# A change to a kernel

A Trainium2 kernel in Tile for eight cores. Each change is traced through the code before it is run; then its result is given, and at the end why.

## The inputs

From the reference program:

~~~python
kernel_name = 'mk_sandwich_d1_jaxref_r4_043234'
_drawn_inputs = setup_float32
def setup_float32(seed: int=0):
    np.random.seed(seed)
    _w = jnp.asarray
    def _L0_attn_setup():
        import jax, jax.numpy as jnp
        import numpy as np
        D_MODEL = 256
        N_HEADS = 32
        HEAD_DIM = D_MODEL // N_HEADS
        EPS = 1e-05
        key = jax.random.key(0)
        ks = jax.random.split(key, 6)
        B, S = (2, 512)
        scale = 1.0 / np.sqrt(D_MODEL)
        return {'x': jax.random.normal(ks[0], (B, S, D_MODEL), dtype=jnp.float32), 'Wqkv_w': jax.random.normal(ks[1], (3 * D_MODEL, D_MODEL), dtype=jnp.float32) * scale, 'Wqkv_b': jax.random.normal(ks[2], (3 * D_MODEL,), dtype=jnp.float32) * 0.01, 'gn_w': jnp.ones((D_MODEL,), dtype=jnp.float32), 'gn_b': jnp.zeros((D_MODEL,), dtype=jnp.float32), 'out_w': jax.random.normal(ks[3], (D_MODEL, D_MODEL), dtype=jnp.float32) * scale, 'out_b': jax.random.normal(ks[4], (D_MODEL,), dtype=jnp.float32) * 0.01}
    _L0_attn_in = _L0_attn_setup()
    def _L0_ffn_setup():
        import jax, jax.numpy as jnp
        import numpy as np
        TOP_K = 2
        def _ffn(x, gw, uw, dw):
            return jax.nn.silu(x @ gw.T) * (x @ uw.T) @ dw.T
        key = jax.random.key(0)
        ks = jax.random.split(key, 8)
        w = lambda k, shape: jax.random.normal(k, shape, jnp.float32) * 0.02
        return dict(x=jax.random.normal(ks[0], (4, 512, 256), jnp.float32), gate_w=w(ks[1], (8, 256)), expert_gate=w(ks[2], (8, 704, 256)), expert_up=w(ks[3], (8, 704, 256)), expert_down=w(ks[4], (8, 256, 704)), shared_gate=w(ks[5], (704, 256)), shared_up=w(ks[6], (704, 256)), shared_down=w(ks[7], (256, 704)))
    _L0_ffn_in = _L0_ffn_setup()
    _d = {'L0_attn_x': _L0_attn_in['x'], 'L0_attn_Wqkv_w': _L0_attn_in['Wqkv_w'], 'L0_attn_Wqkv_b': _L0_attn_in['Wqkv_b'], 'L0_attn_gn_w': _L0_attn_in['gn_w'], 'L0_attn_gn_b': _L0_attn_in['gn_b'], 'L0_attn_out_w': _L0_attn_in['out_w'], 'L0_attn_out_b': _L0_attn_in['out_b'], 'L0_ffn_gate_w': _L0_ffn_in['gate_w'], 'L0_ffn_expert_gate': _L0_ffn_in['expert_gate'], 'L0_ffn_expert_up': _L0_ffn_in['expert_up'], 'L0_ffn_expert_down': _L0_ffn_in['expert_down'], 'L0_ffn_shared_gate': _L0_ffn_in['shared_gate'], 'L0_ffn_shared_up': _L0_ffn_in['shared_up'], 'L0_ffn_shared_down': _L0_ffn_in['shared_down']}
    _x0 = _d['L0_attn_x']
    _d['L0_attn_x'] = jax.random.normal(jax.random.fold_in(jax.random.key(0), 1), (8, 512, 256), dtype=_x0.dtype)
    del _x0
    return _d
def setup_float32(seed=0):
    import zlib
    import numpy as np
    out = dict(_drawn_inputs(seed))
    spreads = {'L0_attn_gn_w': (1.0, 0.2), 'L0_attn_gn_b': (0.0, 0.1)}
    factors = {}
    for name, (base, spread) in spreads.items():
        noise = np.random.default_rng([zlib.crc32(name.encode()), seed]).standard_normal(out[name].shape)
        drawn = base * np.exp(spread * noise) if base else spread * noise
        out[name] = jnp.asarray(drawn.astype(out[name].dtype))
    for name, factor in factors.items():
        out[name] = (out[name] * factor).astype(out[name].dtype)
    return out
def setup_inputs():
    return {k: jnp.asarray(v).astype(jnp.bfloat16) for k, v in setup_float32(0).items()}
~~~

## The kernel

This version passes the check below.

~~~python
from concourse import mybir
import concourse.bass as bass
from concourse.libnrt import PhysicalAddress, get_dma_mask_from_physical, logical_to_physical_core_id
F32 = mybir.dt.float32
F16 = mybir.dt.float16
BF = mybir.dt.bfloat16
ALU = mybir.AluOpType
AF = mybir.ActivationFunctionType
AX = mybir.AxisListType
ENG = mybir.EngineType
NE = 8
R1 = 32
R2 = 64
HB = 2 * R1
C = 2 * HB + R2
NS = 4
FT = 6
EPS = 1e-5
def input_shard_spec():
    return {"L0_attn_x": (("core_a", "core_b", "hbm"), None, None)}
def kernel(tc, ins, outs):
    nc = tc.nc
    out = outs[0]
    x = ins["L0_attn_x"]
    G8 = [list(range(8))]
    V, S, PE, GP, SP = nc.vector, nc.scalar, nc.tensor, nc.gpsimd, nc.sync
    with tc.sbuf_pool(name="cst", bufs=1) as cst, tc.sbuf_pool(name="wrk", bufs=1) as wrk, \
            tc.sbuf_pool(name="rot", bufs=2) as rot, tc.psum_pool(name="ps", bufs=4) as ps:
        def bank(dt=F32, n=512, name="b", tag="b"):
            return ps.tile([128, n], dt, name=name, tag=tag)
        xs = wrk.tile([128, 4, 256], BF, name="xs")
        for i, q in ((0, SP), (1, S)):
            q.dma_start(out=xs[:, 2 * i:2 * i + 2, :],
                        in_=x[0, 256 * i:256 * i + 256, :].rearrange("(n p) d -> p n d", p=128))
        wqkvT = cst.tile([128, 2, 768], BF, name="wqkvT")
        SP.dma_start_transpose(out=wqkvT[:], in_=ins["L0_attn_Wqkv_w"][:, :])
        bkv = cst.tile([1, 512], BF, name="bkv")
        SP.dma_start(out=bkv[:], in_=ins["L0_attn_Wqkv_b"][256:768].unsqueeze(0))
        bkvb = cst.tile([128, 512], BF, name="bkvb")
        SP.dma_start(out=bkvb[:], in_=ins["L0_attn_Wqkv_b"][256:768].unsqueeze(0).broadcast_to([128, 512]))
        bq = cst.tile([128, 2], BF, name="bq")
        SP.dma_start(out=bq[:], in_=ins["L0_attn_Wqkv_b"][0:256].rearrange("(b p) -> p b", p=128),
                     allow_slow_non_contiguous=True)
        woT = cst.tile([128, 2, 256], BF, name="woT")
        SP.dma_start_transpose(out=woT[:], in_=ins["L0_attn_out_w"][:, :])
        wgus = cst.tile([128, 2, 2, 704], BF, name="wgus")
        SP.dma_start_transpose(out=wgus[:, :, 0, :], in_=ins["L0_ffn_shared_gate"][:, :])
        SP.dma_start_transpose(out=wgus[:, :, 1, :], in_=ins["L0_ffn_shared_up"][:, :])
        wds = cst.tile([128, FT, 256], BF, name="wds")
        SP.dma_start_transpose(out=wds[:, 0:5, :], in_=ins["L0_ffn_shared_down"][:, 0:640])
        SP.dma_start_transpose(out=wds[:, 5:6, :], in_=ins["L0_ffn_shared_down"][:, 576:704])
        eg = ins["L0_ffn_expert_gate"][:, :, :].rearrange("e f d -> (e f) d")
        eu = ins["L0_ffn_expert_up"][:, :, :].rearrange("e f d -> (e f) d")
        ed = ins["L0_ffn_expert_down"][:, :, :].rearrange("e d f -> (e d) f")
        wgu = cst.tile([128, 2, 2, NE * 704], BF, name="wgu")
        wd = cst.tile([128, 5, NE * 256], BF, name="wd")
        wdl = cst.tile([128, 1, NE * 256], BF, name="wdl")
        for q in range(4):
            t = slice(1408 * q, 1408 * q + 1408)
            SP.dma_start_transpose(out=wgu[:, :, 0, t], in_=eg[t, :])
            SP.dma_start_transpose(out=wgu[:, :, 1, t], in_=eu[t, :])
            if q == 0:
                SP.dma_start_transpose(out=wdl[:], in_=ed[:, 576:704])
            SP.dma_start_transpose(out=wd[:, :, 512 * q:512 * q + 512], in_=ed[512 * q:512 * q + 512, 0:640])
        zer = cst.tile([128, 512], BF, name="zer")
        V.memset(zer[:], 0.0)
        junk = cst.tile([128, 4], F32, name="junk")
        epst = cst.tile([128, 1], F32, name="epst")
        V.memset(epst[:], EPS)
        S.activation(junk[:, 0:1], epst[:], AF.Sqrt)
        nhalf = cst.tile([128, 2], F32, name="nhalf")
        V.memset(nhalf[:], -0.5)
        one1 = cst.tile([1, 128], BF, name="one1")
        V.memset(one1[:], 1.0)
        warm = bank(name="warm")
        for _ in range(9):
            PE.matmul(warm[:], lhsT=zer[:, 0:128], rhs=zer[:], start=True, stop=True)
        idn = cst.tile([128, 128], F16, name="idn")
        GP.memset(idn[:], 0.0)
        GP.affine_select(out=idn[:], in_=idn[:], compare_op=ALU.not_equal, fill=1.0, base=0,
                         pattern=[[-1, 128]], channel_multiplier=1)
        idb = cst.tile([128, 128], BF, name="idb")
        GP.tensor_copy(idb[:], idn[:])
        bd = cst.tile([128, 16, 8], F32, name="bd")
        GP.memset(bd[:], 0.125)
        GP.affine_select(out=bd[:], in_=bd[:], compare_op=ALU.is_ge, fill=0.0, base=0,
                         pattern=[[-8, 16], [0, 8]], channel_multiplier=1)
        GP.affine_select(out=bd[:], in_=bd[:], compare_op=ALU.is_ge, fill=0.0, base=7,
                         pattern=[[8, 16], [0, 8]], channel_multiplier=-1)
        bdf = bd[:].rearrange("p a b -> p (a b)")
        bm = cst.tile([128, 128], F32, name="bm")
        GP.tensor_scalar(bm[:], bdf, 8.0, None, ALU.mult)
        ones = cst.tile([128, 128], F16, name="ones")
        GP.memset(ones[:], 1.0)
        tri = cst.tile([128, 128], F16, name="tri")
        GP.affine_select(out=tri[:], in_=ones[:], compare_op=ALU.is_ge, fill=0.0, base=0,
                         pattern=[[1, 128]], channel_multiplier=-1)
        iot = cst.tile([128, R2, 32], F16, name="iot")
        GP.iota(iot[:], pattern=[[1, R2], [0, 32]], base=1, channel_multiplier=0, allow_small_or_imprecise_dtypes=True)
        io8 = cst.tile([128, 8], F32, name="io8")
        GP.iota(io8[:], pattern=[[1, 8]], base=0, channel_multiplier=0, allow_small_or_imprecise_dtypes=True)
        gnw = cst.tile([128, 2], BF, name="gnw")
        gnb = cst.tile([128, 2], BF, name="gnb")
        for t, src in ((gnw, ins["L0_attn_gn_w"][:]), (gnb, ins["L0_attn_gn_b"][:])):
            GP.dma_start(out=t[:], in_=src.rearrange("(b p) -> p b", p=128), allow_slow_non_contiguous=True)
        ob = cst.tile([1, 256], BF, name="ob")
        GP.dma_start(out=ob[:], in_=ins["L0_attn_out_b"][:].unsqueeze(0))
        gw8 = cst.tile([8, 256], BF, name="gw8")
        GP.dma_start(out=gw8[:], in_=ins["L0_ffn_gate_w"][:, :])
        hs = wrk.tile([128, FT, 512], BF, name="hs")
        GP.memset(hs[0:64, 5, :], 0.0)
        hC, hA = [], []
        for e in range(4):
            for l, n, nm in ((hC, C, "hC"), (hA, C - HB, "hA")):
                t = wrk.tile([128, FT, n], BF, name=nm + str(e))
                GP.memset(t[0:64, 5, :], 0.0)
                l.append(t)
        hB = wrk.tile([128, FT, 2, NE - NS, R1], BF, name="hB")
        GP.memset(hB[0:64, 5], 0.0)
        def after(first, then, why):
            tc.add_manual_dep(first.ins, then.ins.name, mybir.DependencyInfo(
                mybir.DependencyClass.NoSync, mybir.DependencyReason.DATA), reason=why)
        wmix = cst.tile([128, NE, 2, 128], BF, name="wmix")
        wmixs = cst.tile([128, 2, 128], BF, name="wmixs")
        def mix(e, behind=None):
            a, off, t = (wgus, 0, wmixs[:]) if e == NE else (wgu, 704 * e, wmix[:, e])
            ins_ = GP.tensor_copy(t.rearrange("p k (g f) -> p k g f", g=2), a[:, :, :, off + 640:off + 704])
            if behind is not None:
                after(ins_, behind, "pool order")
        last = {}
        def ln_stats(src, i, st, mv):
            last["bn"] = V.bn_stats(st[:, i, :], src)
            return V.bn_aggr(mv[:, i, :], st[:, i, :])
        def rstd_of(mv, rs):
            S.activation(rs, mv, AF.Sqrt, bias=epst[:])
            V.reciprocal(rs, rs)
        def rstd_pool(mv, rs):
            GP.tensor_scalar(rs, mv, EPS, None, ALU.add)
            return GP.tensor_tensor(rs, rs, nhalf[:, 0:mv.shape[1]], ALU.pow)
        def half(i):
            return slice(2 * i, 2 * i + 2)
        def transposed(dst, src, hh, evac):
            tr_ = []
            p = bank(F16, 1024, "pT")
            pv = p[:, 0:512].rearrange("p (k t) -> p k t", k=2)
            for i in range(2):
                for k in range(2):
                    tr_.append(PE.transpose(pv[:, k, 128 * i:128 * i + 128],
                                            src[:, 2 * hh + i, 128 * k:128 * k + 128], idn[:]))
            evac(dst[:, :, 256 * hh:256 * hh + 256], pv)
            return tr_
        st1 = wrk.tile([128, 4, 6], F32, name="st1")
        mv1 = wrk.tile([128, 4, 2], F32, name="mv1")
        rs1 = wrk.tile([128, 4], F32, name="rs1")
        xn = wrk.tile([128, 4, 256], F16, name="xn")
        xnT = wrk.tile([128, 2, 512], F16, name="xnT")
        for hh in range(2):
            for i in range(2 * hh, 2 * hh + 2):
                ln_stats(xs[:, i, :], i, st1, mv1)
                rstd_of(mv1[:, i, 1:2], rs1[:, i:i + 1])
                V.tensor_scalar(xn[:, i, :], xs[:, i, :], mv1[:, i, 0:1], rs1[:, i:i + 1], ALU.subtract, ALU.mult)
            tr = transposed(xnT, xn, hh, V.tensor_copy if hh else S.copy)[-1]
        kv = wrk.tile([128, 4, 512], BF, name="kv")
        for i in range(4):
            p = bank(tag="f")
            if i % 2:
                after(PE.matmul(p[:], lhsT=one1[:], rhs=bkv[:], start=True, stop=False), tr, "bias behind the transposes")
            for k in range(2):
                PE.matmul(p[:], lhsT=xnT[:, k, 128 * i:128 * i + 128], rhs=wqkvT[:, k, 256:768],
                          start=(k == 0 and i % 2 == 0), stop=(k == 1))
            if i % 2:
                S.copy(kv[:, i, :], p[:])
            else:
                V.tensor_tensor(kv[:, i, :], p[:], bkvb[:], ALU.add)
        qT = wrk.tile([128, 2, 512], BF, name="qT")
        for b in range(2):
            p = bank()
            for k in range(2):
                PE.matmul(p[:], lhsT=wqkvT[:, k, 128 * b:128 * b + 128], rhs=xnT[:, k, :],
                          start=(k == 0), stop=(k == 1))
            S.activation(qT[:, b, :], p[:], AF.Identity, bias=bq[:, b:b + 1])
        M = wrk.tile([128, 2, 128], BF, name="M")
        for b in range(2):
            p = bank()
            for i in range(4):
                PE.matmul(p[:, 0:128], lhsT=kv[:, i, 128 * b:128 * b + 128],
                          rhs=kv[:, i, 256 + 128 * b:256 + 128 * b + 128], start=(i == 0), stop=(i == 3))
            V.tensor_tensor(M[:, b, :], p[:, 0:128], bm[:], ALU.mult)
        st2 = wrk.tile([128, 2, 6], F32, name="st2")
        mv2 = wrk.tile([128, 2, 3], F32, name="mv2")
        gn = wrk.tile([128, 2, 3], F32, name="gn")
        gv = wrk.tile([128, 2], F32, name="gv")
        gsc = wrk.tile([128, 2], F32, name="gsc")
        gbi = wrk.tile([128, 2], F32, name="gbi")
        pc = []
        for b in range(2):
            p = bank(name="ctx", tag="f")
            PE.matmul(p[:], lhsT=M[:, b, :], rhs=qT[:, b, :], start=True, stop=True)
            pc.append(p)
        po = [bank(name="po") for _ in range(4)]
        for p in po:
            PE.matmul(p[:, 0:256], lhsT=one1[:], rhs=ob[:], start=True, stop=False)
        pg = bank(name="pgn", tag="f")
        for b in range(2):
            V.bn_stats(st2[:, b, :], pc[b][:])
            V.bn_aggr(mv2[:, b, 0:2], st2[:, b, :])
            V.scalar_tensor_tensor(mv2[:, b, 1:2], mv2[:, b, 0:1], mv2[:, b, 0:1], mv2[:, b, 1:2], ALU.mult, ALU.add)
            GP.tensor_scalar(mv2[:, b, 2:3], mv2[:, b, 0:1], -1.0, None, ALU.mult)
        PE.matmul(pg[:, 0:6], lhsT=bdf, rhs=mv2[:].rearrange("p b c -> p (b c)"), start=True, stop=True)
        V.tensor_copy(gn[:].rearrange("p b c -> p (b c)"), pg[:, 0:6])
        for b in range(2):
            c = slice(b, b + 1)
            V.scalar_tensor_tensor(gv[:, c], gn[:, b, 0:1], gn[:, b, 2:3], gn[:, b, 1:2], ALU.mult, ALU.add)
        V.tensor_scalar(gv[:], gv[:], 0.0, None, ALU.max)
        rstd_of(gv[:], gv[:])
        V.tensor_tensor(gsc[:], gv[:], gnw[:], ALU.mult)
        for b in range(2):
            c = slice(b, b + 1)
            V.scalar_tensor_tensor(gbi[:, c], gn[:, b, 2:3], gsc[:, c], gnb[:, c], ALU.mult, ALU.add)
        gT = wrk.tile([128, 2, 512], F16, name="gT")
        for hh in range(2):
            t = slice(256 * hh, 256 * hh + 256)
            S.activation(gT[:, 0, t], pc[0][:, t], AF.Identity, bias=gbi[:, 0:1], scale=gsc[:, 0:1])
            V.tensor_scalar(gT[:, 1, t], pc[1][:, t], gsc[:, 1:2], gbi[:, 1:2], ALU.mult, ALU.add)
        st3 = wrk.tile([128, 4, 6], F32, name="st3")
        mv3 = wrk.tile([128, 4, 2], F32, name="mv3")
        rs3 = wrk.tile([128, 4], F32, name="rs3")
        x1 = wrk.tile([128, 4, 256], F32, name="x1")
        st4 = wrk.tile([128, 4, 6], F32, name="st4")
        mv4 = wrk.tile([128, 4, 2], F32, name="mv4")
        rs4 = wrk.tile([128, 4], F32, name="rs4")
        x2 = wrk.tile([128, 4, 256], F16, name="x2")
        for i in range(4):
            p = po[i]
            for b in range(2):
                PE.matmul(p[:, 0:256], lhsT=gT[:, b, 128 * i:128 * i + 128], rhs=woT[:, b, :],
                          start=False, stop=(b == 1))
        x2T = wrk.tile([128, 2, 512], F16, name="x2T")
        big = wrk.tile([128, 256], F32, name="big")
        bigq = wrk.tile([128, 256], BF, name="bigq")
        warm3 = bank(name="warm3", tag="f")
        sm3 = wrk.tile([128, 4], F32, name="sm3")
        nm3 = wrk.tile([128, 4], F32, name="nm3")
        for hh in range(2):
            for i in range(2 * hh, 2 * hh + 2):
                c = slice(i, i + 1)
                if hh == 0:
                    ln_stats(po[i][:, 0:256], i, st3, mv3)
                    act = S.activation(rs3[:, c], mv3[:, i, 1:2], AF.Sqrt, bias=epst[:])
                    V.reciprocal(rs3[:, c], rs3[:, c])
                else:
                    after(S.activation(big[:], po[i][:, 0:256], AF.Identity, accum_out=sm3[:, c]), act,
                          "second half behind the first on the scalar engine")
                    GP.tensor_scalar(nm3[:, c], sm3[:, c], -1.0 / 4096, None, ALU.mult)
                    S.activation(bigq[:] if i == 2 else big[:], po[i][:, 0:256], AF.Square, bias=nm3[:, c], scale=1.0 / 16,
                                 accum_out=mv3[:, i, 1:2])
                    rstd_pool(mv3[:, i, 1:2], rs3[:, c])
                    if i == 2:
                        for _ in range(11):
                            PE.matmul(warm3[:, 0:256], lhsT=bigq[:, 0:128], rhs=bigq[:], start=True, stop=True)
                ins_ = V.scalar_tensor_tensor(x1[:, i, :], po[i][:, 0:256], rs3[:, c], xs[:, i, :], ALU.mult, ALU.add)
                if hh:
                    after(ins_, dve, "second half behind the first on the vector engine")
                agg = ln_stats(x1[:, i, :], i, st4, mv4)
                if hh == 0:
                    sq4 = S.activation(rs4[:, c], mv4[:, i, 1:2], AF.Sqrt, bias=epst[:])
                    V.reciprocal(rs4[:, c], rs4[:, c])
                else:
                    pow4 = rstd_pool(mv4[:, i, 1:2], rs4[:, c])
                for j in (i,) if hh == 0 else (2, 3) if i == 3 else ():
                    ins_ = V.tensor_scalar(x2[:, j, :], x1[:, j, :], mv4[:, j, 0:1], rs4[:, j:j + 1],
                                           ALU.subtract, ALU.mult)
                    if hh:
                        after(ins_, agg, "statistics first")
            dve = ins_
            tr2 = transposed(x2T, x2, hh, V.tensor_copy)
        GP.tensor_scalar(mv3[:, 2:4, 0], nm3[:, 2:4], -16.0, None, ALU.mult)
        silu0 = S.activation(junk[:, 1:2], epst[:], AF.Silu)
        after(silu0, sq4, "one table switch")
        gT8 = cst.tile([128, 2, 8], BF, name="gT8")
        pgt = bank(BF, 1024, "pgt")
        for k in range(2):
            PE.transpose(pgt[:, 8 * k:8 * k + 8], gw8[:, 128 * k:128 * k + 128], idb[0:8, 0:8])
        V.tensor_copy(gT8[:].rearrange("p a b -> p (a b)"), pgt[:, 0:16])
        pl = bank(name="pl")
        for i in range(4):
            for k in range(2):
                PE.matmul(pl[:, 8 * i:8 * i + 8], lhsT=x2T[:, k, 128 * i:128 * i + 128], rhs=gT8[:, k, :],
                          start=(k == 0), stop=(k == 1))
        lg = wrk.tile([128, 4, 8], F32, name="lg")
        V.tensor_copy(lg[:].rearrange("p a b -> p (a b)"), pl[:, 0:32])
        mx = wrk.tile([128, 4, 8], F32, name="mx")
        mi = wrk.tile([128, 4, 8], mybir.dt.uint32, name="mi")
        for i in range(4):
            V.max(mx[:, i, :], lg[:, i, :])
            V.max_index(mi[:, i, :], mx[:, i, :], lg[:, i, :])
        mif = wrk.tile([128, 4, 2], F32, name="mif")
        V.tensor_copy(mif[:], mi[:, :, 0:2])
        mk = wrk.tile([128, 4, 8], F16, name="mk")
        mk2 = wrk.tile([128, 4, 8], F16, name="mk2")
        i8b = io8[:].unsqueeze(1).broadcast_to([128, 4, 8])
        V.tensor_tensor(mk[:], i8b, mif[:, :, 0:1].broadcast_to([128, 4, 8]), ALU.is_equal)
        V.tensor_tensor(mk2[:], i8b, mif[:, :, 1:2].broadcast_to([128, 4, 8]), ALU.is_equal)
        V.tensor_tensor(mk[:], mk[:], mk2[:], ALU.add)
        pr = bank(name="pr")
        prv = pr[:, 0:32].rearrange("p (a b) -> p a b", a=4)
        PE.matmul(prv, lhsT=tri[:], rhs=mk[:], start=True, stop=True)
        rm = wrk.tile([128, 4, 8], F16, name="rm")
        V.tensor_tensor(rm[:], prv, mk[:], ALU.mult)
        mo = wrk.tile([128, 4, 8], F16, name="mo")
        V.tensor_scalar(mo[:], rm[:], R1 + 0.5, None, ALU.is_gt)
        pr2 = bank(name="pr2")
        pv2 = pr2[:, 0:32].rearrange("p (a b) -> p a b", a=4)
        PE.matmul(pv2, lhsT=tri[:], rhs=mo[:], start=True, stop=False)
        for j in range(3):
            PE.matmul(pv2[:, j + 1:4, :], lhsT=ones[:], rhs=mo[:, j:j + 1, :].broadcast_to([128, 3 - j, 8]),
                      start=False, stop=(j == 2))
        P1 = wrk.tile([128, R1, 4, NE], F16, name="P1")
        V.tensor_tensor(P1[:].rearrange("p r i e -> p r (i e)"), iot[:, 0:R1, :],
                        rm[:].rearrange("p i e -> p (i e)").unsqueeze(1).broadcast_to([128, R1, 32]), ALU.is_equal)
        pm = wrk.tile([128, 4, 8], F16, name="pm")
        V.tensor_tensor(pm[:], pv2, mo[:], ALU.mult)
        P2 = wrk.tile([128, R2, 4, NE], F16, name="P2")
        p2_built = V.tensor_tensor(P2[:].rearrange("p r i e -> p r (i e)"), iot[:],
                        pm[:].rearrange("p i e -> p (i e)").unsqueeze(1).broadcast_to([128, R2, 32]), ALU.is_equal)
        full = wrk.tile([128, 1], mybir.dt.int32, name="full")
        V.tensor_reduce(full[96:128, :], pv2[96:128, 3, :], AX.X, ALU.max)
        f5 = wrk.tile([128, 4, 256], F32, name="f5")
        drop = wrk.tile([128, 4, 8], F32, name="drop")
        xg = wrk.tile([128, 2, 3, NE, HB], F16, name="xg")
        def dispatch1(hh):
            for k in range(2):
                p = bank()
                for j in range(2):
                    i = 2 * hh + j
                    PE.matmul(p[:, 256 * j:256 * j + 256].rearrange("p (r e) -> p r e", e=NE),
                              lhsT=x2[:, i, 128 * k:128 * k + 128], rhs=P1[:, :, i, :], start=True, stop=True)
                (S.copy if k else V.tensor_copy)(xg[:, k, 1 - hh].rearrange("p e s -> p s e"),
                                                 p[:].rearrange("p (s e) -> p s e", e=NE))
        dispatch1(0)
        dispatch1(1)
        for k in range(2):
            p = bank()
            for i in range(4):
                PE.matmul(p[:].rearrange("p (r e) -> p r e", e=NE), lhsT=x2[:, i, 128 * k:128 * k + 128],
                          rhs=P2[:, :, i, :], start=(i == 0), stop=(i == 3))
            (S.copy if k else V.tensor_copy)(xg[:, k, 2].rearrange("p e r -> p r e"),
                                             p[:].rearrange("p (r e) -> p r e", e=NE))
        pool_last = [None]
        loaded = {}
        def behind_load(ins_, eng):
            if eng in loaded:
                after(ins_, loaded.pop(eng), "the count is loaded early")
            return ins_
        def gate_up(a, off, mx_, xk, n, h, pool_mult=False, ordered=True, tag="f"):
            per = 512 // n
            def mm(o, k, g, j):
                behind_load(PE.matmul(shaped(o), lhsT=a[:, k, g, off + 128 * j:off + 128 * j + 128], rhs=xk(k),
                                      start=(k == 0), stop=(k == 1)), ENG.PE)
            def shaped(o):
                return o if len(xk(0).shape) == 2 else o.rearrange("p (a b) -> p a b", b=HB)
            def mixed(o):
                for k in range(2):
                    last["mm"] = PE.matmul(shaped(o), lhsT=mx_[:, k, :], rhs=xk(k), start=(k == 0), stop=(k == 1))
            groups = [list(range(j, min(j + per, 5))) for j in range(0, 5, per)]
            for js in groups:
                m = len(js)
                pgp, pup = bank(name="pg", tag=tag), bank(name="pu", tag=tag)
                for g, pp in ((0, pgp), (1, pup)):
                    for jj, j in enumerate(js):
                        for k in range(2):
                            mm(pp[:, jj * n:jj * n + n], k, g, j)
                tail = m < per
                if tail:
                    mixed(pgp[:, m * n:m * n + n])
                w = (m + tail) * n
                sl = rot.tile([128, 512], BF, name="sl", bufs=3) if ordered else kv[:, js[0] % 4]
                act_ = S.activation(sl[:, 0:w], pgp[:, 0:w], AF.Silu)
                behind_load(act_, ENG.Activation)
                last["silu"] = act_
                if ordered:
                    after(act_, silu0, "one table switch")
                up, mult = pup, V.tensor_tensor
                if pool_mult:
                    up, mult = rot.tile([128, 512], BF, name="su", bufs=3), GP.tensor_tensor
                    S.copy(up[:, 0:m * n], pup[:, 0:m * n])
                pool_last[0] = mult(h[:, js[0]:js[0] + m, :], sl[:, 0:m * n].rearrange("p (a b) -> p a b", a=m),
                     up[:, 0:m * n].rearrange("p (a b) -> p a b", a=m), ALU.mult)
                if pool_mult:
                    after(pool_last[0], pow4, "pool order")
                else:
                    behind_load(pool_last[0], ENG.DVE)
                if tail:
                    last["mult"] = V.tensor_tensor(h[64:128, 5, :], sl[0:64, m * n:w], pgp[64:128, m * n:w], ALU.mult)
        def wdown(e, f):
            return wdl[:, 0, 256 * e:256 * e + 256] if f == 5 else wd[:, f, 256 * e:256 * e + 256]
        ysh = wrk.tile([128, 4, 256], BF, name="ysh")
        mix(NE)
        for hh in range(2):
            t = slice(256 * hh, 256 * hh + 256)
            gate_up(wgus, 0, wmixs, lambda k: x2T[:, k, t], 256, hs[:, :, t], True)
            if hh == 0:
                for t_ in tr2:
                    after(t_, last["mm"], "the first half's matmuls first")
            if hh == 1:
                mix(0, pool_last[0])
                mix(1, pool_last[0])
                mix(2, pool_last[0])
                mix(3, pool_last[0])
        def down_shared(i):
            p = bank()
            for f in range(FT):
                PE.matmul(p[:, 0:256], lhsT=hs[:, f, 128 * i:128 * i + 128], rhs=wds[:, f, :],
                          start=(f == 0), stop=(f == FT - 1))
            return p[:, 0:256]
        for i in range(4):
            (S.copy if i % 2 else V.tensor_copy)(ysh[:, i, :], down_shared(i))
        ex = wrk.tile([128, 4, 8], F32, name="ex")
        en = wrk.tile([128, 4, 8], F32, name="en")
        V.tensor_tensor(ex[:], lg[:], mx[:, :, 0:1].broadcast_to([128, 4, 8]), ALU.subtract)
        S.activation(ex[:], ex[:], AF.Tanh, scale=0.5)
        V.tensor_scalar(en[:], ex[:], -1.0, 1.0, ALU.mult, ALU.add)
        V.reciprocal(en[:], en[:])
        V.tensor_scalar(ex[:], ex[:], 1.0, None, ALU.add)
        V.tensor_tensor(ex[:], ex[:], en[:], ALU.mult)
        Z = wrk.tile([128, 4], F32, name="Z")
        Z2 = wrk.tile([128, 4], F32, name="Z2")
        V.tensor_reduce(Z[:], ex[:], AX.X, ALU.add)
        V.tensor_tensor(ex[:], ex[:], mk[:], ALU.mult)
        V.tensor_reduce(Z2[:], ex[:], AX.X, ALU.add)
        V.scalar_tensor_tensor(Z2[:], Z[:], 1e-20, Z2[:], ALU.mult, ALU.add)
        V.reciprocal(Z2[:], Z2[:])
        w = wrk.tile([128, 4, 8], F16, name="w")
        V.tensor_tensor(w[:], ex[:], Z2[:].unsqueeze(2).broadcast_to([128, 4, 8]), ALU.mult)
        Wz = wrk.tile([128, 4, NE - NS, R1], F16, name="Wz")
        W1 = wrk.tile([128, NS, 4, R1], F16, name="W1")
        W2 = wrk.tile([128, 4, NE, R2], F16, name="W2")
        T1 = wrk.tile([128, NS, 128], F16, name="T1")
        Tz = wrk.tile([128, 4, 128], F16, name="Tz")
        T2 = wrk.tile([128, 16, 128], F16, name="T2")
        for i in range(4):
            for o, es in ((W1[:, :, (i + 2) % 4, :], slice(0, NS)), (Wz[:, i], slice(NS, NE))):
                ins_ = GP.tensor_tensor(o, P1[:, :, i, es].rearrange("p r e -> p e r"),
                                        w[:, i, es].unsqueeze(2).broadcast_to([128, es.stop - es.start, R1]), ALU.mult)
        mix(4, ins_)
        mix(5, ins_)
        SP.dma_start_transpose(out=T1[:], in_=W1[:].rearrange("p e i r -> p (e i r)"))
        SP.dma_start_transpose(out=Tz[:], in_=Wz[:].rearrange("p i e r -> p (i e r)"))
        for hh in range(2):
            t = slice(2 * hh, 2 * hh + 2)
            ins_ = GP.tensor_tensor(W2[:, t], P2[:, :, t, :].rearrange("p r i e -> p i e r"),
                                    w[:, t, :].unsqueeze(3).broadcast_to([128, 2, NE, R2]), ALU.mult)
            if hh == 0:
                mix(6, ins_)
                mix(7, ins_)
        SP.dma_start_transpose(out=T2[:], in_=W2[:].rearrange("p i e r -> p (i e r)"))
        y1 = wrk.tile([128, NS // 2, 512], BF, name="y1")
        y2 = wrk.tile([128, NS // 2, 256], BF, name="y2")
        yA = wrk.tile([128, 4, 256], BF, name="yA")
        yP = wrk.tile([128, (NE - NS) // 2, 256], BF, name="yP")
        def down(q, h, c0, n, y, evac, tag="b"):
            p = bank(tag=tag)
            for b in range(n):
                for f in range(FT):
                    for r in range(2):
                        PE.matmul(p[64 * r:64 * r + 64, 256 * b:256 * b + 256],
                                  lhsT=h[(2 * q + r) % 4][:, f, c0 + 64 * b:c0 + 64 * b + 64],
                                  rhs=wdown(2 * q + r, f), start=(f == 0), stop=(f == FT - 1))
            evac(y, p[:, 0:256 * n])
        def down1(q):
            p = bank()
            for r in range(2):
                for f in range(FT):
                    PE.matmul(p[:, 256 * r:256 * r + 256], lhsT=hC[2 * q + r][:, f, 0:128], rhs=wdown(2 * q + r, f),
                              start=(f == 0), stop=(f == FT - 1))
            S.copy(y1[:, q, :], p[:])
            down(q, hC, 128, 1, y2[:, q, :], V.tensor_copy)
        def ffn(e, segs, n, h):
            gate_up(wgu, 704 * e, wmix[:, e], lambda k: xg[:, k, segs, e, :], n, h[e % 4])
        def dropped_tokens(count):
            with tc.If(count > R2, preferred_fallthrough_block=True):
                V.tensor_scalar(drop[:], pm[:], R2 + 0.5, None, ALU.is_gt)
                V.tensor_tensor(drop[:], drop[:], w[:], ALU.mult)
                V.tensor_copy(f5[:], ysh[:])
                with tc.For_i(0, NE, 1) as e:
                    V.tensor_copy(wgus[:], wgu[:, :, :, bass.ds(e * 704, 704)])
                    V.tensor_copy(wmixs[:], wmix[:, bass.ds(e, 1)].rearrange("p a k f -> p (a k) f"))
                    V.tensor_copy(wds[:, 0:5, :], wd[:, :, bass.ds(e * 256, 256)])
                    V.tensor_copy(wds[:, 5, :], wdl[:, 0, bass.ds(e * 256, 256)])
                    for hh in range(2):
                        t = slice(256 * hh, 256 * hh + 256)
                        gate_up(wgus, 0, wmixs, lambda k: x2T[:, k, t], 256, hs[:, :, t], ordered=False, tag="b")
                    for i in range(4):
                        V.scalar_tensor_tensor(f5[:, i, :], down_shared(i), drop[:, i, bass.ds(e, 1)], f5[:, i, :],
                                               ALU.mult, ALU.add)
                V.tensor_copy(ysh[:], f5[:])
        def second_pass(e):
            pgp, pup = bank(name="pg", tag="f"), bank(name="pu", tag="f")
            def mm(o, w_):
                for k in range(2):
                    PE.matmul(o, lhsT=w_(k), rhs=xg[:, k, 0, e, :], start=(k == 0), stop=(k == 1))
            for g, pp in ((0, pgp), (1, pup)):
                for f in range(5):
                    o = 704 * e + 128 * f
                    mm(pp[:, 64 * f:64 * f + 64], lambda k: wgu[:, k, g, o:o + 128])
                if g == 0:
                    mm(pp[:, 320:384], lambda k: wmix[:, e, k, :])
            sl = rot.tile([128, 512], BF, name="sl", bufs=3)
            last["silu"] = S.activation(sl[:, 0:384], pgp[:, 0:384], AF.Silu)
            V.tensor_tensor(hB[:, 0:5, :, e - NS, :], sl[:, 0:320].rearrange("p (a j r) -> p a j r", a=5, j=2),
                            pup[:, 0:320].rearrange("p (a j r) -> p a j r", a=5, j=2), ALU.mult)
            last["mult"] = V.tensor_tensor(hB[64:128, 5, :, e - NS, :],
                                           sl[0:64, 320:384].rearrange("p (j r) -> p j r", j=2),
                                           pgp[64:128, 320:384].rearrange("p (j r) -> p j r", j=2), ALU.mult)
        def down4(o, h):
            mms = []
            for f in range(FT):
                for e in range(4):
                    mms.append(PE.matmul(o[R1 * e:R1 * e + R1, :], lhsT=h(f, e), rhs=wdown(NS + e, f),
                              start=(f == 0), stop=(f == FT - 1), tile_position=(0, R1 * e)))
            return mms
        for e in range(NE):
            if e < NS:
                ffn(e, slice(0, 3), C, hC)
            else:
                ffn(e, slice(1, 3), C - HB, hA)
            if e == 0:
                loads, (count,) = nc.values_load_multi_w_load_instructions(
                    full[127:128, 0:1], skip_runtime_bounds_check_because="it is only compared")
                for ld in loads:
                    loaded[ld.ins.engine] = ld
            if e in (2, 4):
                down1(e // 2 - 1)
            if e == NS - 1:
                dropped_tokens(count)
        p = bank(name="dA")
        for i in range(2):
            down4(p[:, 256 * i:256 * i + 256], lambda f, e: hA[e][:, f, R1 * i:R1 * i + R1])
        S.copy(yA[:, 0:2, :].rearrange("p i d -> p (i d)"), p[:])
        for q in range(2):
            down(2 + q, hA, HB, 1, yP[:, q, :], S.copy if q else V.tensor_copy, "f")
        st5 = wrk.tile([128, 4, 6], F32, name="st5")
        mv5 = wrk.tile([128, 4, 2], F32, name="mv5")
        rs5 = wrk.tile([128, 4], F32, name="rs5")
        c3 = wrk.tile([128, 4], F32, name="c3")
        after(V.tensor_tensor(c3[:], mv3[:, :, 0], rs3[:], ALU.mult), p2_built, "late")
        c5 = wrk.tile([128, 4], F32, name="c5")
        fin = wrk.tile([128, 4, 256], BF, name="fin")
        allf = wrk.tile([128, 4, 8, 256], BF, name="allf")
        comb = [bank(name="comb")[:, 0:256] for _ in range(4)]
        for i in range(4):
            PE.matmul(comb[i], lhsT=idb[:], rhs=ysh[:, i, :], start=True, stop=False)
        for q in range(NS // 2):
            for i in range(4):
                PE.matmul(comb[i], lhsT=T2[:, 4 * i + q, :], rhs=y2[:, q, :], start=False, stop=False)
        for e in range(NS):
            for i in range(4):
                g = slice(32 * ((i + 2) % 4), 32 * ((i + 2) % 4) + 32)
                PE.matmul(comb[i], lhsT=T1[g, e, :], rhs=y1[g, e // 2, 256 * (e % 2):256 * (e % 2) + 256],
                          start=False, stop=False)
        def combine(tiles):
            for i in tiles:
                p = comb[i]
                for q in range(2):
                    PE.matmul(p, lhsT=T2[:, 4 * i + 2 + q, :], rhs=yP[:, q, :], start=False, stop=False)
                PE.matmul(p, lhsT=Tz[:, i, :], rhs=yA[:, i, :], start=False, stop=True)
                ln_stats(p, i, st5, mv5)
        def finish(i):
            c = slice(i, i + 1)
            S.activation(rs5[:, c], mv5[:, i, 1:2], AF.Sqrt, bias=epst[:])
            V.reciprocal(rs5[:, c], rs5[:, c])
            ins_ = V.tensor_scalar(f5[:, i, :], comb[i], mv5[:, i, 0:1], rs5[:, c], ALU.subtract, ALU.mult)
            V.tensor_tensor(fin[:, i, :], f5[:, i, :], x1[:, i, :], ALU.add)
            return ins_
        for i in range(2, 4):
            GP.tensor_scalar(x1[:, i, :], x1[:, i, :], c3[:, i:i + 1], None, ALU.subtract)
        combine((0, 1))
        rstd_pool(mv5[:, 0:2, 1], rs5[:, 0:2])
        for n in range(4):
            second_pass(NS + n)
            if n == 0:
                h = slice(0, 2)
                after(V.tensor_tensor(c5[:, h], mv5[:, h, 0], rs5[:, h], ALU.mult), last["mult"], "the pass first")
                V.scalar_tensor_tensor(c5[:, h], c5[:, h], -1.0, c3[:, h], ALU.mult, ALU.subtract)
            elif n < 3:
                i = n - 1
                c = slice(i, i + 1)
                after(S.activation(f5[:, i, :], comb[i], AF.Identity, bias=c5[:, c], scale=rs5[:, c]),
                      last["silu"], "the pass first")
                if i == 0:
                    after(V.tensor_tensor(fin[:, i, :], f5[:, i, :], x1[:, i, :], ALU.add), last["mult"], "the pass first")
            else:
                after(V.tensor_tensor(fin[:, 1, :], f5[:, 1, :], x1[:, 1, :], ALU.add), last["mult"], "the pass first")
        after(S.activation(junk[:, 2:3], epst[:], AF.Sqrt), last["silu"], "one table switch")
        for j in range(2):
            p = bank(name="dB", tag="f")
            mms = down4(p[:, 0:256], lambda f, e: hB[:, f, j, e, :])
            if j:
                for m_ in mms:
                    after(m_, mms0[-1], "tile 2 first")
            mms0 = mms
            (S.copy if j else V.tensor_copy)(yA[:, 2 + j, :], p[:, 0:256])
            combine((2 + j,))
            if j:
                after(last["bn"], f5_2, "tile 2 first")
            f5_2 = finish(2 + j)
        shares = [allf[:, i] for i in range(4)]
        with tc.collective(replica_groups=G8, shared_outs=shares, sems=4) as cc:
            for arm in tc.SwitchCoreId([ENG.Pool, ENG.SP]):
                first = arm.logical - arm.logical % 8
                phys = [logical_to_physical_core_id(first + r, arm.node_id_4, trn_type="TRN2") for r in range(8)]
                me = arm.logical % 8
                if me == 0:
                    cc.wait_entry_barrier(synchronizes=shares)
                    total = sum(bin(get_dma_mask_from_physical(phys[r], phys[0])).count("1") for r in range(1, 8))
                    for i in range(4):
                        cc.wait_inc(cc.sems[i], total, acquire=[shares[i]])
                        SP.dma_start(out=out[0, 128 * i:128 * i + 128, :], in_=fin[:, i, :])
                        SP.dma_start(out=out[1:8, 128 * i:128 * i + 128, :].rearrange("r p d -> p r d"),
                                     in_=allf[:, i, 1:8])
                else:
                    pa = PhysicalAddress.from_phys(phys[0], node_id=arm.node_id_4)
                    for i in range(4):
                        cc.remote_dma(allf[:, i, me], fin[:, i, :], remote_sem=cc.sems[i], pid=pa.pnc,
                                      routing_id=pa.rid,
                                      dma_engine_mask=get_dma_mask_from_physical(phys[me], phys[0]))
~~~

## The check

Each version is built for the chip and then run in the instruction-level simulator with its race detector on. The run must end, and the outputs must be finite and agree with the reference within bounds. A version can fail by a data race, a semaphore race, a deadlock, NaN or inf, wrong values, a read of memory that it has not written, or a refusal by the build. The simulator fills memory that was never written with NaN and refuses most reads of bytes that still belong to an earlier tile. Tile gives a tile its slot at its first write; tiles of one tag take their slots in the order in which the code first writes them, while other ready work may be reordered; a deadlock over slots is found when the kernel is built.

## Change 1, to the kernel above

~~~diff
--- before.py
+++ after.py
@@ -273,7 +273,7 @@
                     if hh:
                         after(ins_, agg, "statistics first")
             dve = ins_
-            tr2 = transposed(x2T, x2, hh, V.tensor_copy)
+            tr2 = transposed(x2T, x2, hh, V.tensor_copy if hh else S.copy)
         GP.tensor_scalar(mv3[:, 2:4, 0], nm3[:, 2:4], -16.0, None, ALU.mult)
         silu0 = S.activation(junk[:, 1:2], epst[:], AF.Silu)
         after(silu0, sq4, "one table switch")
@@ -313,7 +313,7 @@
         pv2 = pr2[:, 0:32].rearrange("p (a b) -> p a b", a=4)
         PE.matmul(pv2, lhsT=tri[:], rhs=mo[:], start=True, stop=False)
         for j in range(3):
-            PE.matmul(pv2[:, j + 1:4, :], lhsT=ones[:], rhs=mo[:, j:j + 1, :].broadcast_to([128, 3 - j, 8]),
+            ranked = PE.matmul(pv2[:, j + 1:4, :], lhsT=ones[:], rhs=mo[:, j:j + 1, :].broadcast_to([128, 3 - j, 8]),
                       start=False, stop=(j == 2))
         P1 = wrk.tile([128, R1, 4, NE], F16, name="P1")
         V.tensor_tensor(P1[:].rearrange("p r i e -> p r (i e)"), iot[:, 0:R1, :],
@@ -327,25 +327,6 @@
         V.tensor_reduce(full[96:128, :], pv2[96:128, 3, :], AX.X, ALU.max)
         f5 = wrk.tile([128, 4, 256], F32, name="f5")
         drop = wrk.tile([128, 4, 8], F32, name="drop")
-        xg = wrk.tile([128, 2, 3, NE, HB], F16, name="xg")
-        def dispatch1(hh):
-            for k in range(2):
-                p = bank()
-                for j in range(2):
-                    i = 2 * hh + j
-                    PE.matmul(p[:, 256 * j:256 * j + 256].rearrange("p (r e) -> p r e", e=NE),
-                              lhsT=x2[:, i, 128 * k:128 * k + 128], rhs=P1[:, :, i, :], start=True, stop=True)
-                (S.copy if k else V.tensor_copy)(xg[:, k, 1 - hh].rearrange("p e s -> p s e"),
-                                                 p[:].rearrange("p (s e) -> p s e", e=NE))
-        dispatch1(0)
-        dispatch1(1)
-        for k in range(2):
-            p = bank()
-            for i in range(4):
-                PE.matmul(p[:].rearrange("p (r e) -> p r e", e=NE), lhsT=x2[:, i, 128 * k:128 * k + 128],
-                          rhs=P2[:, :, i, :], start=(i == 0), stop=(i == 3))
-            (S.copy if k else V.tensor_copy)(xg[:, k, 2].rearrange("p e r -> p r e"),
-                                             p[:].rearrange("p (r e) -> p r e", e=NE))
         pool_last = [None]
         loaded = {}
         def behind_load(ins_, eng):
@@ -410,11 +391,37 @@
         def down_shared(i):
             p = bank()
             for f in range(FT):
-                PE.matmul(p[:, 0:256], lhsT=hs[:, f, 128 * i:128 * i + 128], rhs=wds[:, f, :],
-                          start=(f == 0), stop=(f == FT - 1))
+                last["down"] = PE.matmul(p[:, 0:256], lhsT=hs[:, f, 128 * i:128 * i + 128], rhs=wds[:, f, :],
+                                         start=(f == 0), stop=(f == FT - 1))
+                if f == 0:
+                    last["down0"] = last["down"]
             return p[:, 0:256]
-        for i in range(4):
-            (S.copy if i % 2 else V.tensor_copy)(ysh[:, i, :], down_shared(i))
+        S.copy(ysh[:, 0, :], down_shared(0))
+        after(last["down0"], ranked, "fills the wait for the one-hots")
+        xg = wrk.tile([128, 2, 3, NE, HB], F16, name="xg")
+        first_mm = []
+        def dispatch1(hh):
+            for k in range(2):
+                p = bank()
+                for j in range(2):
+                    i = 2 * hh + j
+                    first_mm.append(PE.matmul(p[:, 256 * j:256 * j + 256].rearrange("p (r e) -> p r e", e=NE),
+                                              lhsT=x2[:, i, 128 * k:128 * k + 128], rhs=P1[:, :, i, :],
+                                              start=True, stop=True))
+                    after(first_mm[-1], last["down"], "fills the wait for the one-hots")
+                (S.copy if k else V.tensor_copy)(xg[:, k, 1 - hh].rearrange("p e s -> p s e"),
+                                                 p[:].rearrange("p (s e) -> p s e", e=NE))
+        dispatch1(0)
+        dispatch1(1)
+        for k in range(2):
+            p = bank()
+            for i in range(4):
+                PE.matmul(p[:].rearrange("p (r e) -> p r e", e=NE), lhsT=x2[:, i, 128 * k:128 * k + 128],
+                          rhs=P2[:, :, i, :], start=(i == 0), stop=(i == 3))
+            (S.copy if k else V.tensor_copy)(xg[:, k, 2].rearrange("p e r -> p r e"),
+                                             p[:].rearrange("p (r e) -> p r e", e=NE))
+        for i in range(1, 4):
+            (V.tensor_copy if i % 2 else S.copy)(ysh[:, i, :], down_shared(i))
         ex = wrk.tile([128, 4, 8], F32, name="ex")
         en = wrk.tile([128, 4, 8], F32, name="en")
         V.tensor_tensor(ex[:], lg[:], mx[:, :, 0:1].broadcast_to([128, 4, 8]), ALU.subtract)
~~~

### Trace

1. The hunks in order.
 - Hunk 1: the `x2T` evacuation for `hh=0` moves from the vector to the scalar engine. It touches `x2T[:, :, 0:256]` and a `pT` bank (tag "b").
 - Hunk 2: `ranked` names the matmul in the `pr2` loop, which ends at j=2.
 - Hunk 3: the `xg` tile, `dispatch1`, both calls and the P2 gather leave their place before the shared `gate_up`.
 - Hunk 4: `down_shared` records `last["down"]` and `last["down0"]`. Shared tile 0 is evacuated by `S.copy` first, with an edge to `ranked`. The dispatch block returns with an edge from each of its first-pass matmuls to `last["down"]`. Shared tiles 1 to 3 come after, with engines swapped.

2. Hunk 1 operands. `evac(dst[:, :, 256 * hh:256 * hh + 256], pv)` becomes an `S.copy` from an F16 PSUM view, [128, 2, 256], into F16 SBUF. The PSUM page of the Trainium skill lets ScalarE read any dtype at a multiple of its element size, and the destination is SBUF, so the PSUM write rule for narrow dtypes is not involved. The source elements were written by four F16 transposes, with unit step and runs of 128. Nothing here is illegal.

3. Can the new `S.copy` close a cycle on the scalar queue? It waits for transposes of `x2[:, 0:2]`, which wait for `rs4[:, 0:2]`, hence for `sq4` at i=1. `silu0` is placed behind `sq4`, and the second-half `Identity` passes are placed behind `act`. None of those waits for the copy. The first shared `Silu` does need the copy, through gate matmuls that read `x2T[:, k, 0:256]`, and it is issued after it. The dependence goes one way.

4. Which transposes does `tr2` hold afterwards? The loop still assigns it each trip, so it holds the four for hh=1. `after(t_, last["mm"], ...)` puts them behind the shared first half's last mixed matmul. That matmul needs only the first half of `x2T`, `wgus`, `wmixs` and tag "f" banks. The second half of `x2T` still follows the first half's gate work, and the new copy feeds rather than follows that work.

5. Hunk 2 semantics. The loop runs j=0, 1, 2 with counts 3, 2, 1 of tiles; the operands are untouched, and `ranked` is the j=2 matmul with `stop=True`. It is a PE instruction, used only as the target of an order edge from another PE instruction, `last["down0"]`.

6. Does `down0` after `ranked` make a loop? `ranked` needs `mo`, from `rm`, `pr`, `mk`, `mi`, `lg`, `pl`, and so all of `x2T`. The second half of `x2T` needs `tr2`, which sits behind the first shared gate half. `down0` needs `hs[:, 0, 0:128]`, written by the pool multiplies of that same first half, and those sit behind `pow4`. No producer of `ranked` reads `hs`, `ysh` or a `down_shared` bank. The chain is x2 first half, gate half 0, transposes half 1, logits, `ranked`, `down0`.

7. The edge in `dispatch1`: at each append, what is `last["down"]`? `S.copy(ysh[:, 0, :], down_shared(0))` runs f=0..5, so it is the f=5 matmul of shared tile 0. `down_shared(1..3)` are called after both dispatch calls. Eight matmuls (hh 0,1; k 0,1; j 0,1) get that target, which was already emitted. `last["down0"]` is set at f=0 and is read before any later call overwrites it. The P2 gather has no explicit edge, but it uses later "b" tiles.

8. Tag "b" slots, four of them. Written order is now po0–po3, pT, pT, pgt, pl, pr, pr2, shared 0, dispatch ×4, P2 ×2, shared 1, 2, 3, then the `down1` banks.
 - First trip: shared 0 needs a slot from among pgt, pl, pr and the second pT. All are read by vector copies or `rm`, none of which waits on shared 0.
 - `pr2` is read by `mo`-scaled `pm` and by `full`; both run on the vector engine from finished matmuls.
 - Middle trip: dispatch banks need `P1` and `x2` and are released by the `xg` copies. `P1` needs only `iot` and `rm`. `xg` is bufs=1 with a single tile, so its writes wait for no older tile.
 - Last trip: shared 3 needs all of `hs`, including its second half, and a slot released by dispatch or P2 copies. These do not wait for shared tiles 1 to 3.
 No tile waits for one written after it.

9. Tag "f" against tag "b". Each shared half takes six "f" banks (groups [0,1], [2,3], [4], two each) with four slots. They are released by `Silu`, the `S.copy` into `su`, and the tail multiply. The pool multiplies free `sl` and `su`, three slots each, behind `pow4`. None of these reads `xg` or a dispatch bank, so putting the dispatch later cannot hold "f". Expert `gate_up` reads `xg` and comes after both.

10. Names and first reads. `xg` is now allocated below `gate_up`, whose body does not name it; the readers `ffn` and `second_pass` use it at call time, much later. All three segments are written before: `1 - hh` gives segments 1 and 0, and the gather gives 2. For dispatch the view `p e s -> p s e` covers 64 slots, 32 per j, so each segment is fully written. `first_mm` is only a Python list. `f5` and `drop` stay defined above. The footprint has no new tile.

11. PSUM flags. Each dispatch bank has two `start=True, stop=True` matmuls on disjoint halves, columns 0–255 and 256–511. The skill's PSUM page says the second start clears bits and not data, and neither half accumulates again, so both results stand. The P2 bank has one group of four. The shared bank has one group of six, not interleaved with another in its bank. The engine swap on `ysh` gives scalar for 0 and 2, vector for 1 and 3. Each reads its own bank, and the copy waits for the f=5 matmul by its data dependence.

12. Later overwrites. `dropped_tokens` rewrites `wgus`, `wmixs`, `wds` and `hs` in its conditional, after every shared matmul in code order; the tracked accesses order these writes behind shared tiles 1 to 3. Its calls of `down_shared` also set `last["down"]`, but no later line reads that name. `c3`, placed behind `p2_built`, and the `values_load` of `full` keep their producers.

13. Values. The same sums with the same rounding reach `x2T`, `xg` and `ysh`; only the copying engine differs, with fp32 internal arithmetic on each. Tie or threshold changes in the top-2 are not expected, because an F16-to-F16 copy is exact.

14. Weighing. The riskiest new access is the dispatch write of `xg` and of its banks behind shared tile 0, since a misplaced edge there would stall tag "b". It closes on `after(first_mm[-1], last["down"], ...)` pointing to an earlier matmul whose inputs need no dispatch result. The remaining doubt is the builder's scheduling under the extra edges. The forecast is a pass.

Verdict before the run: it passes the check (chance of passing: 90 in 100).

### Result

The version passed the check.

## Why change 1 passed

A near version deadlocked:

~~~text
concourse.bass_interp.DeadlockException: Deadlock detected!
Core 0, ins I-477, InstMatmult from kernel.py::337 deadlocked waiting for instruction I-604, InstMatmult from kernel.py::415 to start in instruction I-477
Core 0, ins I-478, InstMatmult from kernel.py::337 deadlocked waiting for instruction I-604, InstMatmult from kernel.py::415 to start in instruction I-478
Core 0, ins I-478, InstMatmult from kernel.py::337 deadlocked waiting for instruction I-477, InstMatmult from kernel.py::337 to start in instruction I-478
Core 0, ins I-479, InstTensorCopy from kernel.py::340 deadlocked waiting for instruction I-477, InstMatmult from kernel.py::337 to complete in instruction I-479
[cut]
~~~

From that version to this one:

~~~diff
--- before.py
+++ after.py
@@ -328,25 +328,4 @@
         f5 = wrk.tile([128, 4, 256], F32, name="f5")
         drop = wrk.tile([128, 4, 8], F32, name="drop")
-        xg = wrk.tile([128, 2, 3, NE, HB], F16, name="xg")
-        first_mm = []
-        def dispatch1(hh):
-            for k in range(2):
-                p = bank()
-                for j in range(2):
-                    i = 2 * hh + j
-                    first_mm.append(PE.matmul(p[:, 256 * j:256 * j + 256].rearrange("p (r e) -> p r e", e=NE),
-                                              lhsT=x2[:, i, 128 * k:128 * k + 128], rhs=P1[:, :, i, :],
-                                              start=True, stop=True))
-                (S.copy if k else V.tensor_copy)(xg[:, k, 1 - hh].rearrange("p e s -> p s e"),
-                                                 p[:].rearrange("p (s e) -> p s e", e=NE))
-        dispatch1(0)
-        dispatch1(1)
-        for k in range(2):
-            p = bank()
-            for i in range(4):
-                PE.matmul(p[:].rearrange("p (r e) -> p r e", e=NE), lhsT=x2[:, i, 128 * k:128 * k + 128],
-                          rhs=P2[:, :, i, :], start=(i == 0), stop=(i == 3))
-            (S.copy if k else V.tensor_copy)(xg[:, k, 2].rearrange("p e r -> p r e"),
-                                             p[:].rearrange("p (r e) -> p r e", e=NE))
         pool_last = [None]
         loaded = {}
@@ -418,10 +397,30 @@
                     last["down0"] = last["down"]
             return p[:, 0:256]
-        for i in range(4):
+        S.copy(ysh[:, 0, :], down_shared(0))
+        after(last["down0"], ranked, "fills the wait for the one-hots")
+        xg = wrk.tile([128, 2, 3, NE, HB], F16, name="xg")
+        first_mm = []
+        def dispatch1(hh):
+            for k in range(2):
+                p = bank()
+                for j in range(2):
+                    i = 2 * hh + j
+                    first_mm.append(PE.matmul(p[:, 256 * j:256 * j + 256].rearrange("p (r e) -> p r e", e=NE),
+                                              lhsT=x2[:, i, 128 * k:128 * k + 128], rhs=P1[:, :, i, :],
+                                              start=True, stop=True))
+                    after(first_mm[-1], last["down"], "fills the wait for the one-hots")
+                (S.copy if k else V.tensor_copy)(xg[:, k, 1 - hh].rearrange("p e s -> p s e"),
+                                                 p[:].rearrange("p (s e) -> p s e", e=NE))
+        dispatch1(0)
+        dispatch1(1)
+        for k in range(2):
+            p = bank()
+            for i in range(4):
+                PE.matmul(p[:].rearrange("p (r e) -> p r e", e=NE), lhsT=x2[:, i, 128 * k:128 * k + 128],
+                          rhs=P2[:, :, i, :], start=(i == 0), stop=(i == 3))
+            (S.copy if k else V.tensor_copy)(xg[:, k, 2].rearrange("p e r -> p r e"),
+                                             p[:].rearrange("p (r e) -> p r e", e=NE))
+        for i in range(1, 4):
             (V.tensor_copy if i % 2 else S.copy)(ysh[:, i, :], down_shared(i))
-            if i == 0:
-                after(last["down0"], ranked, "fills the wait for the one-hots")
-                for m_ in first_mm:
-                    after(m_, last["down"], "fills the wait for the one-hots")
         ex = wrk.tile([128, 4, 8], F32, name="ex")
         en = wrk.tile([128, 4, 8], F32, name="en")
~~~

The weakest place is tag "b", four slots whose tiles are first written in code order. `after(first_mm[-1], last["down"], ...)` makes all eight first-pass dispatch matmuls follow the last matmul of shared tile 0. That is satisfiable only if tile 0's bank does not itself need a slot held by dispatch. Here `S.copy(ysh[:, 0, :], down_shared(0))` stands before `dispatch1(0)`, so its bank precedes the four dispatch banks and the two P2 banks. It takes a slot freed by earlier banks such as `pgt`, `pl` or `pr`, none of whose readers needs a dispatch result.

In the near version the same edges were kept, but the dispatch and the P2 gather stood earlier: six "b" tiles came before tile 0's bank, and only four slots exist. The message shows matmul I-477 waiting for I-604, a matmul, to start, and copy I-479 waiting for I-477 to complete. Counted from the hunk headers of the diff, line 337 is the matmul in `dispatch1`, line 340 its copy and line 415 the matmul in `down_shared`. The closing leg is not in the printed part of the message. It follows from the first-write order: the bank that I-604 writes gets its slot only after the dispatch and P2 banks, whose slots only copies such as I-479 release. The rule, tiles of one tag written first in code order, comes from the statement of the check; the edges come from the code. `down0` behind `ranked` adds no return path, since nothing before `ranked` reads `hs` or `ysh`.

On a chip. No chip run of this version is shown, and a pass in the simulator leaves that open.

The trace in hindsight. The forecast was right. One detail of step 8 is wrong without harm: shared tile 3 reads `hs[:, f, 384:512]`, so it needs only the second half of `hs`, not all of it. Steps 7 and 8 decided it: step 7 fixes the eight edges on shared tile 0's f=5 matmul, and step 8 lists "shared 0, dispatch ×4, P2 ×2", so the target's bank comes first. Recounted: 2 × 2 × 2 = 8 matmuls, six later "b" banks before shared tile 1, four slots, six "f" banks per shared half. Step 13 took equal rounding of the copies on both engines as given; the pass shows that the values stay within the check's bounds. The pass also settles step 14's doubt about scheduling under the extra edges.

To carry over. When an order edge makes early work follow a later matmul, check that the later matmul's bank comes before the early work's banks in the code order of their shared tag. If it comes after them and the edge holds back the first write of one of those banks, the edge and the first-write order contradict each other and form a cycle.
